# A change to a kernel

A Trainium2 kernel in Tile. Each change is traced through the code before it is run; then its result is given, and at the end why.

## The inputs

From the reference program:

~~~python
kernel_name = 'mk_decoder_postln_d1_seqx_r4_1c490b'
~~~

The reference program's inputs, by name, type and shape:

~~~text
x: float32 [16, 256, 512]
fside_S2_0: float32 [256]
ctx_2048: float32 [16, 256, 512]
L0_attn_w_norm: float32 [512]
L0_attn_W_in: float32 [2576, 512]
L0_attn_w_conv: float32 [1024, 1, 4]
L0_attn_dt_bias: float32 [16]
L0_attn_A_log: float32 [16]
L0_attn_W_h2i: float32 [1024, 16]
L0_attn_W_out: float32 [512, 1024]
L0_xattn_k: float32 [32, 512]
L0_ffn_W: float32 [512, 512]
L0_ffn_b: float32 [512]
L0_ffn_lora_A: float32 [8, 16, 512]
L0_ffn_lora_B: float32 [8, 512, 16]
L0_ffn_gate_w: float32 [8, 512]
L0_ffn_gate_b: float32 [8]
~~~

## The kernel

This version passes the check below.

~~~python
from contextlib import ExitStack
import concourse.bass as bass
import concourse.tile as tile
from concourse import mybir
from concourse.masks import make_identity
from concourse._compat import with_exitstack
F32 = mybir.dt.float32
AF = mybir.ActivationFunctionType
ALU = mybir.AluOpType
AX = mybir.AxisListType
PSUM = bass.MemoryType.PSUM
P = 128
B, S, D = 16, 256, 512
KD = D // P
NTOK = B * S
DI = 1024
NI = DI // P
H1, NST = 16, 16
HT = H1 * NST // P
HH = P // NST
RMS_EPS = 1.1920929e-07
LN_EPS = 1e-05
GT = 512
TT = GT // P
GB = GT // S
NH = 8
HX = S // NH
NL = D // P
NE, R = 8, 16
ER = NE * R
def layer_norm_stats(nc, pool, nhalf, src, tag):
    st = pool.tile([P, 6], F32, tag=f"st_{tag}", name=f"st_{tag}")
    nc.vector.bn_stats(st, src)
    mv = pool.tile([P, 2], F32, tag=f"mv_{tag}", name=f"mv_{tag}")
    nc.vector.bn_aggr(mv, st)
    ve = pool.tile([P, 1], F32, tag=f"ve_{tag}", name=f"ve_{tag}")
    nc.vector.tensor_scalar_add(ve, mv[:, 1:2], LN_EPS)
    rs = pool.tile([P, 1], F32, tag=f"rs_{tag}", name=f"rs_{tag}")
    nc.gpsimd.tensor_tensor(rs, ve, nhalf[:, 0:1], ALU.pow)
    return mv, rs
@with_exitstack
def decoder_kernel(
    ctx: ExitStack,
    tc: tile.TileContext,
    x,
    xT,
    ctxT,
    skip,
    toep,
    w_norm,
    Wxi,
    Wz,
    Wbc,
    WdtT,
    w_conv,
    dt_bias,
    A_log,
    Wh2iT,
    WoutT,
    WffnT,
    b_ffn,
    WglT,
    gate_b,
    loraB,
    out,
):
    nc = tc.nc
    const = ctx.enter_context(tc.tile_pool(name="const", bufs=1))
    ident = const.tile([P, P], F32, name="ident")
    make_identity(nc, ident)
    nhalf = const.tile([P, TT], F32, name="nhalf")
    nc.gpsimd.memset(nhalf, -0.5)
    ctx.enter_context(tc.manual_schedule())
    dram = ctx.enter_context(tc.tile_pool(name="dram", bufs=1, space=bass.MemoryType.DRAM))
    SH = S // P
    first = [dram.tile([B, P, D], F32, name=f"first{i}") for i in range(SH)]
    wp = ctx.enter_context(tc.tile_pool(name="w", bufs=1))
    big = ctx.enter_context(tc.tile_pool(name="big", bufs=2))
    q2 = ctx.enter_context(tc.tile_pool(name="q2", bufs=2))
    q3 = ctx.enter_context(tc.tile_pool(name="q3", bufs=3))
    ps_t = ctx.enter_context(tc.tile_pool(name="ps_t", bufs=2, space=PSUM))
    ps_s = ctx.enter_context(tc.tile_pool(name="ps_s", bufs=2, space=PSUM))
    def load_h(h):
        T = q2.tile([P, D], F32, tag="T", name="T")
        nc.sync.dma_start(T, toep[h])
        cT = q3.tile([P, NL, P], F32, tag="cT", name="cT")
        nc.sync.dma_start(cT, ctxT[h].rearrange("(c p) t -> p c t", p=P))
        return T, cT
    def load_v(h):
        vn = q3.tile([P, D], F32, tag="vn", name="vn", bufs=1)
        sh, hs = divmod(h, P // NH)
        nc.sync.dma_start(vn, first[sh][:, hs * NH : (hs + 1) * NH, :])
        return vn
    def turned_v(vn):
        tr = ps_t.tile([P, NL, P], F32, tag="tr", name="tr")
        for lc in range(NL):
            nc.tensor.transpose(tr[:, lc, :], vn[:, lc * P : (lc + 1) * P], ident)
        vT = q2.tile([P, NL, P], F32, tag="vT", name="vT")
        nc.scalar.copy(vT, tr)
        return vT
    def new_kv():
        return big.tile([P, NL, B, NH, NH], F32, tag="big", name="kv")
    def products(vT, cT, kv, mb):
        nc.vector.tensor_tensor(
            kv[:, mb],
            vT[:, mb].rearrange("p (b i) -> p b i", i=NH).unsqueeze(2)
            .to_broadcast([P, B, NH, NH]),
            cT[:, mb].rearrange("p (b j) -> p b j", j=NH).unsqueeze(3)
            .to_broadcast([P, B, NH, NH]),
            ALU.mult,
        )
    with ExitStack() as s1:
        w1 = s1.enter_context(tc.tile_pool(name="w1", bufs=1))
        xp = s1.enter_context(tc.tile_pool(name="x1", bufs=2 * TT))
        p1 = s1.enter_context(tc.tile_pool(name="p1", bufs=1))
        p2 = s1.enter_context(tc.tile_pool(name="p2", bufs=2))
        gp = s1.enter_context(tc.tile_pool(name="gp", bufs=NI))
        ps_mm = s1.enter_context(tc.tile_pool(name="ps_mm", bufs=4, space=PSUM))
        xg = x.rearrange("b (c p) d -> (b c) p d", p=P)
        xTg = xT.rearrange("(k p) n -> p k n", p=P)
        NG = NTOK // GT
        def load_x(g):
            xs = []
            for t in range(TT):
                xt = xp.tile([P, D], F32, tag="xt", name="xt")
                nc.sync.dma_start(xt, xg[g * TT + t])
                xs.append(xt)
            return xs
        xnT = p1.tile([P, KD, GT], F32, name="xnT")
        Xs = {
            "11": xnT[:, 0:2, 0:S],
            "12": xnT[:, 0:2, S:],
            "21": xnT[:, 2:4, 0:S],
            "22": xnT[:, 2:4, S:],
        }
        XT = p1.tile([P, 4, 2, S], F32, name="XT")
        for i in range(4):
            Xs[f"T{i + 1}"] = XT[:, i]
        def load_xT(g, queue):
            queue.dma_start(xnT, xTg[:, :, g * GT : (g + 1) * GT])
        A11, A12, A22, S3, S1, S2, S4 = range(7)
        def token_sums(eng):
            eng.tensor_tensor(Xs["T1"], Xs["12"], Xs["11"], ALU.subtract)
            eng.tensor_tensor(Xs["T2"], Xs["22"], Xs["T1"], ALU.subtract)
            eng.tensor_tensor(Xs["T3"], Xs["22"], Xs["12"], ALU.subtract)
            eng.tensor_tensor(Xs["T4"], Xs["21"], Xs["T2"], ALU.subtract)
        def weight_sums(eng, w, p):
            eng.tensor_tensor(w[:, p, S1], w[:, p, S3], w[:, p, A22], ALU.add)
            eng.tensor_tensor(w[:, p, S2], w[:, p, S1], w[:, p, A11], ALU.subtract)
            eng.tensor_tensor(w[:, p, S3], w[:, p, A11], w[:, p, S3], ALU.subtract)
            eng.tensor_tensor(w[:, p, S4], w[:, p, A12], w[:, p, S2], ALU.subtract)
        xs_next = load_x(0)
        wn = wp.tile([P, KD], F32, name="wn")
        nc.scalar.dma_start(wn, w_norm.rearrange("(k p) -> p k", p=P))
        load_xT(0, nc.scalar)
        w_xi = big.tile([P, NI // 2, 7, 2, P], F32, tag="big", name="w_xi")
        for p in range(NI // 2):
            nc.sync.dma_start(w_xi[:, p, 0:4], Wxi[:, p])
        wc = w1.tile([P, NI, 4], F32, name="wc")
        nc.scalar.dma_start(wc, w_conv.rearrange("(c p) o k -> p c (o k)", p=P))
        w_dt = w1.tile([P, KD, 2 * H1], F32, name="w_dt")
        nc.scalar.dma_start(w_dt, WdtT.rearrange("(k p) t -> p k t", p=P))
        dtb = w1.tile([P, H1], F32, name="dtb")
        nc.sync.dma_start(dtb, dt_bias.partition_broadcast(P))
        expA = w1.tile([P, H1], F32, name="expA")
        nc.sync.dma_start(expA, A_log.partition_broadcast(P))
        w_z = big.tile([P, NI // 2, 7, 2, P], F32, tag="big", name="w_z")
        for p in range(NI // 2):
            nc.sync.dma_start(w_z[:, p, 0:4], Wz[:, p])
        w_bc = w1.tile([P, 2, 7, 2, P], F32, name="w_bc")
        nc.sync.dma_start(w_bc[:, :, 0:4], Wbc)
        w_h = w1.tile([P, 2, P], F32, name="w_h")
        nc.gpsimd.memset(w_h, 0.0)
        for q in range(4):
            nc.sync.dma_start(
                w_h[32 * q : 32 * q + H1],
                Wh2iT.rearrange("h (cc q i) -> q h cc i", q=4, i=P)[q],
            )
        w_o = w1.tile([P, NI, D], F32, name="w_o")
        nc.sync.dma_start(w_o, WoutT.rearrange("(c p) d -> p c d", p=P))
        xis = [p1.tile([P, GB, S + 3], F32, name=f"xi{i}") for i in range(4)]
        for t in xis:
            nc.gpsimd.memset(t[:, :, 0:3], 0.0)
        mean = w1.tile([P, 2, NST], F32, name="mean")
        nc.gpsimd.memset(mean, 0.0)
        nc.gpsimd.memset(mean[0:64, 0, :], 1.0 / 64)
        nc.gpsimd.memset(mean[64:128, 1, :], 1.0 / 64)
        sel = w1.tile([P, HT, 4, 2 * H1], F32, name="sel")
        nc.gpsimd.memset(sel, 0.0)
        def bank():
            return ps_mm.tile([P, 512], F32, tag="mm", name="mm")
        def product(ps, w, p, a, b, start=False, stop=False, upon=False):
            for kc in range(2):
                nc.tensor.matmul(
                    ps,
                    w[:, p, a, kc, :],
                    Xs[b][:, kc, :],
                    start=start and kc == 0,
                    stop=stop and kc == 1,
                    skip_group_check=upon,
                )
        count = [0]
        def first_products(w, p):
            third = count[0] % 3 == 2
            count[0] += 1
            al, be = [
                ps_s.tile([P, 512], F32, tag="s", name="s") if third else bank() for _ in range(2)
            ]
            product(al[:, 0:S], w, p, A11, "11", start=True)
            product(al[:, S:], w, p, S2, "T2", stop=True)
            product(be[:, 0:S], w, p, S1, "T1", start=True)
            product(be[:, S:], w, p, S3, "T3", stop=True)
            return al, be
        def first_sums(al, be, to):
            u = p2.tile([P, S], F32, tag="u", name="u", bufs=3)
            nc.scalar.copy(u, al[:, 0:S])
            nc.vector.tensor_tensor(u, u, al[:, S:], ALU.add)
            nc.vector.tensor_tensor(to[3], u, be[:, S:], ALU.add)
            nc.vector.tensor_tensor(to[3], to[3], be[:, 0:S], ALU.add)
            return u
        def last_products(al, be, w, p):
            product(al[:, 0:S], w, p, A12, "21", upon=True)
            product(be[:, 0:S], w, p, S4, "22", upon=True)
            product(be[:, S:], w, p, A22, "T4", upon=True)
        def last_sums(al, be, u, to, func):
            nc.scalar.activation(to[0], al[:, 0:S], func)
            nc.vector.tensor_tensor(to[1], u, be[:, 0:S], ALU.add)
            nc.vector.tensor_tensor(to[2], u, be[:, S:], ALU.add)
        def rms(xs):
            ss = p2.tile([P, TT], F32, tag="ss", name="ss")
            for t in range(TT):
                sq = p2.tile([P, D], F32, tag="acc", name="sq", bufs=6)
                nc.scalar.activation(sq, xs[t], AF.Square, accum_out=ss[:, t : t + 1])
            ms = p2.tile([P, TT], F32, tag="ms", name="ms")
            nc.vector.tensor_scalar(ms, ss, 1.0 / D, RMS_EPS, ALU.mult, ALU.add)
            rstd = p2.tile([P, TT], F32, tag="rstd", name="rstd")
            nc.gpsimd.tensor_tensor(rstd, ms, nhalf, ALU.pow)
            return rstd
        def along_tokens(rstd):
            ps = ps_t.tile([P, GT], F32, tag="tr", name="rt")
            for t in range(TT):
                nc.tensor.matmul(
                    ps[:, t * P : (t + 1) * P],
                    rstd[:, t : t + 1].to_broadcast([P, P]),
                    ident,
                    start=True,
                    stop=True,
                )
            return ps
        def normed(rt):
            for kc in range(KD):
                nc.vector.scalar_tensor_tensor(
                    xnT[:, kc, :], xnT[:, kc, :], wn[:, kc : kc + 1], rt, ALU.mult, ALU.mult
                )
        bcs = [P, TT, H1]
        def dt_heads():
            d32 = ps_t.tile([P, P], F32, tag="tr", name="d32")
            for kc in range(KD):
                for q in range(TT):
                    nc.tensor.matmul(
                        d32[32 * q : 32 * (q + 1), :],
                        w_dt[:, kc, :],
                        xnT[:, kc, q * P : (q + 1) * P],
                        start=(kc == 0),
                        stop=(kc == KD - 1),
                    )
            dsb = p1.tile([P, P], F32, tag="dsb", name="dsb")
            nc.scalar.copy(dsb, d32)
            return dsb
        def widened(src, ht):
            wide = p2.tile([P, TT, HH, NST], F32, tag="wide", name="wide")
            nc.gpsimd.tensor_copy(
                wide,
                src[:, :, ht * HH : (ht + 1) * HH]
                .unsqueeze(3)
                .to_broadcast([P, TT, HH, NST]),
            )
            return wide
        def small(name):
            return p1.tile(bcs, F32, tag=name, name=name)
        def decays(dsb):
            dtok = ps_t.tile([P, TT, 2 * H1], F32, tag="tr", name="dtok")
            nc.tensor.transpose(dtok.rearrange("p t h -> p (t h)"), dsb, ident)
            dt, ab, e = small("dt"), small("ab"), small("e")
            nc.vector.tensor_tensor(
                dt, dtok[:, :, 0:H1], dtb.unsqueeze(1).to_broadcast(bcs), ALU.add
            )
            nc.vector.tensor_scalar(ab, dt, -1.0, None, ALU.mult)
            nc.vector.tensor_tensor(ab, ab, dt, ALU.max)
            nc.scalar.activation(e, ab, AF.Exp, scale=-1.0)
            yield
            u1, lg = small("u1"), small("lg")
            nc.vector.tensor_scalar_add(u1, e, 1.0)
            nc.scalar.activation(lg, u1, AF.Ln)
            yield
            same = small("same")
            nc.vector.tensor_scalar(same, u1, 1.0, None, ALU.is_equal)
            nc.vector.tensor_tensor(lg, lg, same, ALU.add)
            nc.vector.tensor_scalar_add(u1, u1, -1.0)
            nc.vector.tensor_tensor(u1, u1, same, ALU.add)
            nc.vector.reciprocal(u1, u1)
            nc.vector.tensor_tensor(lg, lg, u1, ALU.mult)
            nc.vector.tensor_tensor(lg, lg, e, ALU.mult)
            nc.vector.tensor_scalar(dt, dt, 0.0, None, ALU.max)
            nc.vector.tensor_tensor(dt, dt, lg, ALU.add)
            dA = small("dA")
            nc.vector.tensor_tensor(dA, dt, expA.unsqueeze(1).to_broadcast(bcs), ALU.mult)
            nc.scalar.activation(dA, dA, AF.Exp, scale=-1.0)
            dts[:] = [dt, dA]
            wides[:] = [widened(dt, 0), widened(dA, 0)]
            yield
        dts, wides = [], []
        def spread(wide):
            ps = ps_t.tile([P, GT], F32, tag="tr", name="bc")
            for t in range(TT):
                nc.tensor.transpose(
                    ps[:, t * P : (t + 1) * P],
                    wide[:, t].rearrange("p h n -> p (h n)"),
                    ident,
                )
            return ps
        for ht in range(HT):
            for q in range(4):
                nc.vector.tensor_reduce(
                    sel[:, ht, q, ht * HH : (ht + 1) * HH],
                    ident.rearrange("p (h n) -> p h n", n=NST),
                    AX.X,
                    ALU.add,
                )
        weight_sums(nc.vector, w_xi, 0)
        weight_sums(nc.vector, w_xi, 1)
        normed(along_tokens(rms(xs_next)))
        token_sums(nc.vector)
        weight_sums(nc.vector, w_xi, 2)
        weight_sums(nc.vector, w_xi, 3)
        nc.scalar.activation(expA, expA, AF.Exp)
        for p in range(NI // 2):
            weight_sums(nc.gpsimd, w_z, p)
        for p in range(2):
            weight_sums(nc.gpsimd, w_bc, p)
        heads = {}
        for g in range(NG):
            xs = xs_next
            more = g + 1 < NG
            if more:
                xs_next = load_x(g + 1)
            else:
                loaded = [load_h(0), load_h(1)]
            accs, zs, silus = [], [], []
            def places(kind, p):
                if kind == "x":
                    two = [t[:, :, 3:] for t in (xis[2 * p % 4], xis[2 * p % 4 + 1])]
                    return [t[:, b, :] for t in two for b in range(GB)]
                if kind == "z":
                    two = [gp.tile([P, GT], F32, tag="zs", name="zs") for _ in range(2)]
                    zs.extend(two)
                else:
                    two = [p2.tile([P, GT], F32, tag=kind, name=kind) for _ in range(2)]
                    (Bs if kind == "b" else Cs).extend(two)
                return [t[:, b * S : (b + 1) * S] for t in two for b in range(GB)]
            Bs, Cs = [], []
            def mixed(c):
                xi = xis[c % 4]
                acc = p2.tile([P, GB, S], F32, tag="acc", name="acc", bufs=6)
                nc.vector.tensor_scalar(acc, xi[:, :, 3:], wc[:, c, 3:4], None, ALU.mult)
                for k in range(2, -1, -1):
                    nc.vector.scalar_tensor_tensor(
                        acc, xi[:, :, k : k + S], wc[:, c, k : k + 1], acc, ALU.mult, ALU.add
                    )
                accs.append(acc)
                silus.append(acc)
            def head_means(ht):
                xm = ps_t.tile([P, GT], F32, tag="tr", name="xm")
                for q in range(4):
                    nc.tensor.matmul(
                        xm[32 * q : 32 * (q + 1), :],
                        mean.rearrange("p h n -> p (h n)"),
                        accs[4 * ht + q].rearrange("p b s -> p (b s)"),
                        start=True,
                        stop=True,
                    )
                m = p2.tile([P, GT], F32, tag="acc", name="m", bufs=6)
                nc.scalar.copy(m, xm)
                return m
            def states(ht, m, dtS, dAS):
                nc.vector.tensor_tensor(m, m, dtS, ALU.mult)
                nc.vector.tensor_tensor(Bs[ht], Bs[ht], m, ALU.mult)
                for b in range(GB):
                    one = Bs[ht][:, b * S : (b + 1) * S]
                    nc.vector.tensor_tensor_scan(
                        one, dAS[:, b * S : (b + 1) * S], one, 0.0, ALU.mult, ALU.add
                    )
            def outputs(ht):
                nc.vector.tensor_tensor(Bs[ht], Bs[ht], Cs[ht], ALU.mult)
            kinds = {"x": w_xi, "z": w_z, "b": w_bc, "c": w_bc}
            order = [("x", 0), ("z", 0), ("x", 1), ("x", 2), ("z", 1), ("x", 3)]
            if g == 0:
                order = [("x", 0), ("x", 1), ("z", 0), ("x", 2), ("z", 1), ("x", 3)]
            order += [("b", 0), ("c", 1), ("z", 2), ("z", 3)]
            before = None
            def finish_products():
                kind, p, al, be, u, to = before
                last_products(al, be, kinds[kind], p)
            def finish_sums():
                kind, p, al, be, u, to = before
                last_sums(al, be, u, to, AF.Silu if kind == "z" else AF.Copy)
                ready, silus[:] = silus[:], []
                for acc in ready:
                    nc.scalar.activation(acc, acc, AF.Silu)
                if kind == "x":
                    mixed(2 * p)
                    mixed(2 * p + 1)
                if kind == "z":
                    nc.scalar.activation(to[1], to[1], AF.Silu)
                    nc.scalar.activation(zs[2 * p + 1], zs[2 * p + 1], AF.Silu)
            for i, (kind, p) in enumerate(order):
                if i == 6:
                    ms = [head_means(0)]
                if i == 7:
                    spreads = [spread(w) for w in wides]
                    wides = [widened(d, 1) for d in dts]
                al, be = first_products(kinds[kind], p)
                if i == 8:
                    ms.append(head_means(1))
                    dtS = spread(wides[0])
                if i == 9:
                    yps = ps_t.tile([P, GT], F32, tag="tr", name="yps")
                    for ht in range(HT):
                        nc.tensor.matmul(
                            yps,
                            sel[:, ht].rearrange("p q h -> p (q h)"),
                            Bs[ht],
                            start=(ht == 0),
                            stop=(ht == HT - 1),
                        )
                if before is not None:
                    finish_products()
                if i == 8:
                    dAS = spread(wides[1])
                to = places(kind, p)
                u = first_sums(al, be, to)
                if before is not None:
                    finish_sums()
                if i == 7:
                    states(0, ms[0], *spreads)
                if i == 8:
                    outputs(0)
                    states(1, ms[1], dtS, dAS)
                    outputs(1)
                    if more:
                        rstd = rms(xs_next)
                if i == 9:
                    yT = p2.tile([P, GT], F32, tag="wide", name="yT")
                    nc.scalar.copy(yT, yps)
                before = (kind, p, al, be, u, to)
                if g == 0:
                    if i == 1:
                        parts = decays(dt_heads())
                    if 1 <= i <= 3:
                        next(parts)
            def spread_heads(cc):
                pss = []
                for q in range(4):
                    ps = bank()
                    nc.tensor.matmul(
                        ps,
                        w_h[32 * q : 32 * (q + 1), cc, :],
                        yT[32 * q : 32 * (q + 1), :],
                        start=True,
                        stop=True,
                    )
                    pss.append(ps)
                return pss
            def gated(cc, pss):
                for q in range(4):
                    z = zs[4 * cc + q]
                    nc.vector.tensor_tensor(z, z, pss[q], ALU.mult)
            finish_products()
            pss = spread_heads(0)
            finish_sums()
            gated(0, pss)
            gated(1, spread_heads(1))
            if more:
                load_xT(g + 1, nc.sync)
                rt = along_tokens(rstd)
            for n, t in enumerate(range(TT) if more else (0, 2, 1, 3)):
                ps = bank()
                for c in range(NI):
                    nc.tensor.matmul(
                        ps,
                        zs[c][:, t * P : (t + 1) * P],
                        w_o[:, c, :],
                        start=(c == 0),
                        stop=(c == NI - 1),
                    )
                    if not more and n == 3 and c == 3:
                        heads["vT"] = turned_v(heads["vn"].pop(0))
                        heads["vn"] = [load_v(1)]
                if not more and n == 3:
                    heads["kv"] = new_kv()
                    for mb in range(NL):
                        products(heads["vT"], loaded[0][1], heads["kv"], mb)
                if more and n == 1:
                    parts = decays(dt_heads())
                r = xs[t]
                nc.vector.scalar_tensor_tensor(r, r, 2.0, ps, ALU.mult, ALU.add)
                mv, rs = layer_norm_stats(nc, p2, nhalf, r, "a")
                nc.vector.tensor_scalar(r, r, mv[:, 0:1], rs, ALU.subtract, ALU.mult)
                bi, sh = divmod(g * TT + t, SH)
                nc.sync.dma_start(first[sh][bi], r)
                if more and n == 0:
                    normed(rt)
                    token_sums(nc.gpsimd)
                if more and n > 0:
                    next(parts)
                if not more and n == 1:
                    heads["vn"] = [load_v(0)]
                if g == 0 and n == 0:
                    skip_bc = wp.tile([P, S], F32, name="skip_bc")
                    nc.sync.dma_start(skip_bc, skip.partition_broadcast(P))
                    w_gl = wp.tile([P, KD, NE + ER], F32, name="w_gl")
                    nc.sync.dma_start(w_gl, WglT.rearrange("(k p) e -> p k e", p=P))
                    w_f = wp.tile([P, KD, D], F32, name="w_f")
                    nc.sync.dma_start(w_f, WffnT.rearrange("(k p) o -> p k o", p=P))
                    w_lb = wp.tile([ER, D], F32, name="w_lb")
                    nc.sync.dma_start(w_lb, loraB)
                    b_bc = wp.tile([P, D], F32, name="b_bc")
                    nc.sync.dma_start(b_bc, b_ffn.partition_broadcast(P))
                    gb_bc = wp.tile([P, NE], F32, name="gb_bc")
                    nc.sync.dma_start(gb_bc, gate_b.partition_broadcast(P))
                    tri = wp.tile([P, NE, NE], F32, name="tri")
                    nc.gpsimd.memset(tri, 0.0)
                    for e in range(1, NE):
                        nc.gpsimd.memset(tri[:, e, 0:e], 1.0)
                    share = wp.tile([P, P], F32, name="share")
                    nc.gpsimd.memset(share, 1.0 / D)
            if g == 1:
                for kc in range(KD):
                    own = w_f[:, kc, kc * P : (kc + 1) * P]
                    nc.vector.tensor_tensor(own, own, ident, ALU.add)
                for w, cols in ((w_f, D), (w_gl, NE + ER)):
                    ps = bank()
                    for kc in range(KD):
                        nc.tensor.matmul(
                            ps[:, 0:cols],
                            share,
                            w[:, kc, :],
                            start=(kc == 0),
                            stop=(kc == KD - 1),
                        )
                    for kc in range(KD):
                        nc.vector.tensor_tensor(
                            w[:, kc, :], w[:, kc, :], ps[:, 0:cols], ALU.subtract
                        )
    with ExitStack() as s2:
        p2 = s2.enter_context(tc.tile_pool(name="r2", bufs=2, reuse_waits="tile"))
        ps_y = s2.enter_context(
            tc.tile_pool(name="ps_y", bufs=2, space=PSUM, reuse_waits="tile")
        )
        full = [P, NL * B, NH]
        def skip_sums(h, vT, cT):
            cf = cT.rearrange("p c (b i) -> p (c b) i", i=NH)
            vf = vT.rearrange("p c (b i) -> p (c b) i", i=NH)
            sk = p2.tile(full, F32, tag="sk", name="sk")
            nc.gpsimd.tensor_tensor(
                sk,
                cf,
                skip_bc[:, h * NH : (h + 1) * NH].unsqueeze(1).to_broadcast(full),
                ALU.mult,
            )
            nc.gpsimd.tensor_tensor(sk, sk, vf, ALU.mult)
            ws = p2.tile([P, NL * B], F32, tag="ws", name="ws")
            nc.vector.tensor_reduce(ws, sk, AX.X, ALU.add)
            return ws
        def skip_and_residual(vT, cT, ws):
            cf = cT.rearrange("p c (b i) -> p (c b) i", i=NH)
            vf = vT.rearrange("p c (b i) -> p (c b) i", i=NH)
            o = p2.tile([P, NL, P], F32, tag="o", name="o")
            of = o.rearrange("p c (b i) -> p (c b) i", i=NH)
            nc.gpsimd.tensor_tensor(of, cf, ws.unsqueeze(2).to_broadcast(full), ALU.mult)
            nc.gpsimd.tensor_tensor(of, of, vf, ALU.add)
            return o
        def convolve(T, kv, lb):
            kvf = kv.rearrange("p c b j i -> p c (b j i)")
            y = ps_y.tile([P, 2, 512], F32, tag="y", name="y")
            for half in range(2):
                for mb in range(lb + 1):
                    nc.tensor.matmul(
                        y[:, half, :],
                        T[:, (lb - mb) * P : (lb - mb + 1) * P],
                        kvf[:, mb, half * 512 : (half + 1) * 512],
                        start=(mb == 0),
                        stop=(mb == lb),
                    )
            return y
        def contract(y, cT, red, lb):
            pr = p2.tile([P, P, NH], F32, tag="pr", name="pr")
            nc.vector.tensor_tensor(
                pr.rearrange("p (b j) i -> p b j i", j=NH),
                y.rearrange("p a (b j i) -> p (a b) j i", j=NH, i=NH),
                cT[:, lb].rearrange("p (b i) -> p b i", i=NH).unsqueeze(2)
                .to_broadcast([P, B, NH, NH]),
                ALU.mult,
            )
            nc.vector.tensor_reduce(red[:, lb], pr, AX.X, ALU.add)
        def centred_squares(src, total, tag):
            nm = p2.tile([P, 1], F32, tag=f"nm_{tag}", name=f"nm_{tag}")
            nc.gpsimd.tensor_scalar(nm, total, -1.0 / D, None, ALU.mult)
            sq = p2.tile([P, D], F32, tag="sq", name="sq")
            var = p2.tile([P, 1], F32, tag=f"var_{tag}", name=f"var_{tag}")
            nc.scalar.activation(sq, src, AF.Square, bias=nm, accum_out=var)
            rs = p2.tile([P, 1], F32, tag=f"rs_{tag}", name=f"rs_{tag}")
            nc.gpsimd.tensor_scalar(var, var, 1.0 / D, LN_EPS, ALU.mult, ALU.add)
            nc.gpsimd.tensor_tensor(rs, var, nhalf[:, 0:1], ALU.pow)
            return nm, rs
        def transposed(src):
            tr = ps_t.tile([P, KD, P], F32, tag="tr", name="tr")
            for kc in range(KD):
                nc.tensor.transpose(tr[:, kc, :], src[kc], ident)
            return tr
        def gates(gl, rs):
            lg = p2.tile([P, NE], F32, tag="lg", name="lg")
            nc.vector.scalar_tensor_tensor(lg, gl[:, 0:NE], rs, gb_bc, ALU.mult, ALU.add)
            nm = p2.tile([P, 1], F32, tag="nm", name="nm")
            nc.vector.tensor_reduce(nm, lg, AX.X, ALU.max, negate=True)
            ex = p2.tile([P, NE], F32, tag="ex", name="ex")
            nc.scalar.activation(ex, lg, AF.Exp, bias=nm)
            sq = [P, NE, NE]
            own = lg.unsqueeze(2).to_broadcast(sq)
            other = lg.unsqueeze(1).to_broadcast(sq)
            cmp = p2.tile([P, NE, 2, NE], F32, tag="cmp", name="cmp")
            nc.vector.tensor_tensor(cmp[:, :, 1, :], other, own, ALU.is_equal)
            nc.vector.tensor_tensor(cmp[:, :, 0, :], other, own, ALU.is_gt)
            nc.vector.tensor_tensor(cmp[:, :, 1, :], cmp[:, :, 1, :], tri, ALU.mult)
            rank = p2.tile([P, NE], F32, tag="rank", name="rank")
            nc.vector.tensor_reduce(rank, cmp, AX.XY, ALU.add)
            den = p2.tile([P, 1], F32, tag="den", name="den")
            nc.vector.scalar_tensor_tensor(
                ex, rank, 1.5, ex, ALU.is_lt, ALU.mult, accum_out=den
            )
            nc.vector.reciprocal(den, den)
            xa = p2.tile([P, NE, R], F32, tag="xa", name="xa")
            nc.vector.scalar_tensor_tensor(
                xa,
                gl[:, NE:].rearrange("p (e r) -> p e r", r=R),
                den,
                ex.unsqueeze(2).to_broadcast([P, NE, R]),
                ALU.mult,
                ALU.mult,
            )
            return xa
        def finish(h, base, rs):
            x3 = p2.tile([P, D], F32, tag="x3", name="x3")
            total = p2.tile([P, 1], F32, tag="sum_c", name="sum_c")
            nc.vector.scalar_tensor_tensor(
                x3, base, rs, b_bc, ALU.mult, ALU.add, accum_out=total
            )
            nm, rs = centred_squares(x3, total, "c")
            nb = p2.tile([P, 1], F32, tag="nb", name="nb")
            nc.gpsimd.tensor_tensor(nb, nm, rs, ALU.mult)
            res = p2.tile([P, D], F32, tag="res", name="res")
            nc.scalar.activation(res, x3, AF.Identity, bias=nb, scale=rs)
            nc.sync.dma_start(out[h * P : (h + 1) * P, :], res)
        vT_next, kv_next, vns = heads["vT"], heads["kv"], heads["vn"]
        ws_next = skip_sums(0, vT_next, loaded[0][1])
        last = None
        for h in range(HX + 1):
            on, nxt, ff = h < HX, h + 1 < HX, last is not None
            if on:
                (T, cT), vT, kv, ws = loaded[0], vT_next, kv_next, ws_next
                loaded = loaded[1:]
                if h + 2 < HX:
                    loaded.append(load_h(h + 2))
                red = p2.tile([P, NL, P], F32, tag="red", name="red")
                if nxt:
                    vT_next = turned_v(vns.pop(0))
                    if h + 2 < HX:
                        vns.append(load_v(h + 2))
                y = convolve(T, kv, 3)
            if ff:
                o_f, red_f, y0_f, cT_f = last
                contract(y0_f, cT_f, red_f, 0)
                nc.vector.tensor_tensor(o_f, o_f, red_f, ALU.add)
            if on:
                o = skip_and_residual(vT, cT, ws)
                if nxt:
                    cT_n = loaded[0][1]
                    kv_next = new_kv()
                    products(vT_next, cT_n, kv_next, 0)
                    products(vT_next, cT_n, kv_next, 1)
                contract(y, cT, red, 3)
            if ff:
                tr = transposed([o_f[:, lc, :] for lc in range(NL)])
                src = tr.rearrange("p c l -> p (c l)")
                sq = p2.tile([P, D], F32, tag="sq", name="sq")
                total = p2.tile([P, 1], F32, tag="sum_b", name="sum_b")
                nc.scalar.activation(sq, src, AF.Identity, accum_out=total)
                _, rs = centred_squares(src, total, "b")
                gl = ps_s.tile([P, NE + ER], F32, tag="s", name="gl")
                for kc in range(KD):
                    nc.tensor.matmul(
                        gl, o_f[:, kc, :], w_gl[:, kc, :], start=(kc == 0), stop=(kc == KD - 1)
                    )
            if on:
                y = convolve(T, kv, 2)
                if nxt:
                    products(vT_next, cT_n, kv_next, 2)
            if ff:
                xa = gates(gl, rs)
                base = ps_s.tile([P, D], F32, tag="s", name="base")
                for kc in range(KD):
                    nc.tensor.matmul(
                        base, o_f[:, kc, :], w_f[:, kc, :], start=(kc == 0), stop=False
                    )
            if on:
                contract(y, cT, red, 2)
                y = convolve(T, kv, 1)
            if nxt:
                products(vT_next, cT_n, kv_next, 3)
                ws_next = skip_sums(h + 1, vT_next, cT_n)
            if ff:
                xat = ps_s.tile([ER, P], F32, tag="s", name="xat")
                nc.tensor.transpose(xat, xa.rearrange("p e r -> p (e r)"), ident)
                xaT = p2.tile([ER, P], F32, tag="xaT", name="xaT")
                nc.scalar.copy(xaT, xat)
            if on:
                contract(y, cT, red, 1)
                y = convolve(T, kv, 0)
            if ff:
                nc.tensor.matmul(base, xaT, w_lb, start=False, stop=True)
                finish(h - 1, base, rs)
            last = (o, red, y, cT) if on else None
def kernel(**inputs):
    import numpy as np
    import concourse.bacc as bacc
    from concourse.bass_utils import run_bass_kernel_spmd
    a = {n: np.asarray(v) for n, v in inputs.items()}
    k = a["L0_xattn_k"]
    kpad = np.zeros((HX, P + D), k.dtype)
    kpad[:, P:] = k
    rows = np.arange(D)[None, :] - np.arange(P)[:, None]
    toep = kpad[:, np.where(rows < 0, 0, rows + P)]
    W_in = a["L0_attn_W_in"]
    def pairs(w):
        w = w.reshape(-1, 2, P, 2, 2, P).transpose(5, 0, 1, 3, 4, 2)
        return np.stack([w[:, :, 0, 0], w[:, :, 0, 1], w[:, :, 1, 1], w[:, :, 1, 0]], axis=2)
    lora_A = a["L0_ffn_lora_A"].reshape(ER, D)
    given = {
        "x": a["x"],
        "xT": a["x"].reshape(NTOK, D).T,
        "ctxT": a["ctx_2048"].reshape(B, HX, NH, D).transpose(1, 3, 0, 2).reshape(HX, D, P),
        "skip": a["fside_S2_0"],
        "toep": toep,
        "w_norm": a["L0_attn_w_norm"],
        "Wxi": pairs(W_in[DI : 2 * DI]),
        "Wz": pairs(W_in[0:DI]),
        "Wbc": pairs(W_in[2 * DI + H1 :]),
        "WdtT": W_in[2 * DI : 2 * DI + 2 * H1].T,
        "w_conv": a["L0_attn_w_conv"],
        "dt_bias": a["L0_attn_dt_bias"],
        "A_log": a["L0_attn_A_log"],
        "Wh2iT": a["L0_attn_W_h2i"].T,
        "WoutT": a["L0_attn_W_out"].T,
        "WffnT": a["L0_ffn_W"].T,
        "b_ffn": a["L0_ffn_b"],
        "WglT": np.concatenate([a["L0_ffn_gate_w"], lora_A], axis=0).T,
        "gate_b": a["L0_ffn_gate_b"],
        "loraB": a["L0_ffn_lora_B"].transpose(0, 2, 1).reshape(ER, D),
    }
    nc = bacc.Bacc("TRN2", target_bir_lowering=False, num_devices=1)
    arrays, args = {}, []
    for name, v in given.items():
        v = np.ascontiguousarray(v)
        arrays[f"in_{name}"] = v
        args.append(
            nc.dram_tensor(f"in_{name}", v.shape, mybir.dt.from_np(v.dtype), kind="ExternalInput").ap()
        )
    args.append(nc.dram_tensor("out_0", (NTOK, D), F32, kind="ExternalOutput").ap())
    with tile.TileContext(nc) as tc:
        decoder_kernel(tc, *args)
    r = run_bass_kernel_spmd(nc, [arrays], core_ids=[0])
    got = r.results[0]["out_0"].reshape(HX, B, NH, D)
    return np.ascontiguousarray(got.transpose(1, 0, 2, 3)).reshape(B, S, D)
~~~

## The check

Each version is built for the chip and then run in the instruction-level simulator with its race detector on. The run must end, and the outputs must be finite and agree with the reference within bounds. A version can fail by a data race, a semaphore race, a deadlock, NaN or inf, wrong values, a read of memory that it has not written, or a refusal by the build. The simulator fills memory that was never written with NaN and refuses most reads of bytes that still belong to an earlier tile. Tile gives a tile its slot at its first write; tiles of one tag take their slots in the order in which the code first writes them, while other ready work may be reordered; a deadlock over slots is found when the kernel is built.

## Change 1, to the kernel above

~~~diff
--- before.py
+++ after.py
@@ -80,12 +80,14 @@
     q3 = ctx.enter_context(tc.tile_pool(name="q3", bufs=3))
     ps_t = ctx.enter_context(tc.tile_pool(name="ps_t", bufs=2, space=PSUM))
     ps_s = ctx.enter_context(tc.tile_pool(name="ps_s", bufs=2, space=PSUM))
-    def load_h(h):
+    def load_T(h):
         T = q2.tile([P, D], F32, tag="T", name="T")
         nc.sync.dma_start(T, toep[h])
+        return T
+    def load_c(h):
         cT = q3.tile([P, NL, P], F32, tag="cT", name="cT")
         nc.sync.dma_start(cT, ctxT[h].rearrange("(c p) t -> p c t", p=P))
-        return T, cT
+        return cT
     def load_v(h):
         vn = q3.tile([P, D], F32, tag="vn", name="vn", bufs=1)
         sh, hs = divmod(h, P // NH)
@@ -327,12 +329,11 @@
                     AX.X,
                     ALU.add,
                 )
-        weight_sums(nc.vector, w_xi, 0)
-        weight_sums(nc.vector, w_xi, 1)
         normed(along_tokens(rms(xs_next)))
+        weight_sums(nc.gpsimd, w_xi, 0)
         token_sums(nc.vector)
-        weight_sums(nc.vector, w_xi, 2)
-        weight_sums(nc.vector, w_xi, 3)
+        for p in range(1, NI // 2):
+            weight_sums(nc.vector, w_xi, p)
         nc.scalar.activation(expA, expA, AF.Exp)
         for p in range(NI // 2):
             weight_sums(nc.gpsimd, w_z, p)
@@ -345,7 +346,7 @@
             if more:
                 xs_next = load_x(g + 1)
             else:
-                loaded = [load_h(0), load_h(1)]
+                Ts, cTs = [load_T(0), load_T(1)], [load_c(0), load_c(1)]
             accs, zs, silus = [], [], []
             def places(kind, p):
                 if kind == "x":
@@ -475,14 +476,13 @@
                 for q in range(4):
                     z = zs[4 * cc + q]
                     nc.vector.tensor_tensor(z, z, pss[q], ALU.mult)
+            pss = spread_heads(0)
             finish_products()
-            pss = spread_heads(0)
             finish_sums()
             gated(0, pss)
             gated(1, spread_heads(1))
             if more:
                 load_xT(g + 1, nc.sync)
-                rt = along_tokens(rstd)
             for n, t in enumerate(range(TT) if more else (0, 2, 1, 3)):
                 ps = bank()
                 for c in range(NI):
@@ -499,7 +499,7 @@
                 if not more and n == 3:
                     heads["kv"] = new_kv()
                     for mb in range(NL):
-                        products(heads["vT"], loaded[0][1], heads["kv"], mb)
+                        products(heads["vT"], cTs[0], heads["kv"], mb)
                 if more and n == 1:
                     parts = decays(dt_heads())
                 r = xs[t]
@@ -509,7 +509,7 @@
                 bi, sh = divmod(g * TT + t, SH)
                 nc.sync.dma_start(first[sh][bi], r)
                 if more and n == 0:
-                    normed(rt)
+                    normed(along_tokens(rstd))
                     token_sums(nc.gpsimd)
                 if more and n > 0:
                     next(parts)
@@ -662,20 +662,18 @@
             nc.scalar.activation(res, x3, AF.Identity, bias=nb, scale=rs)
             nc.sync.dma_start(out[h * P : (h + 1) * P, :], res)
         vT_next, kv_next, vns = heads["vT"], heads["kv"], heads["vn"]
-        ws_next = skip_sums(0, vT_next, loaded[0][1])
+        ws_next = skip_sums(0, vT_next, cTs[0])
         last = None
         for h in range(HX + 1):
             on, nxt, ff = h < HX, h + 1 < HX, last is not None
             if on:
-                (T, cT), vT, kv, ws = loaded[0], vT_next, kv_next, ws_next
-                loaded = loaded[1:]
-                if h + 2 < HX:
-                    loaded.append(load_h(h + 2))
+                T, cT, vT, kv, ws = Ts.pop(0), cTs.pop(0), vT_next, kv_next, ws_next
                 red = p2.tile([P, NL, P], F32, tag="red", name="red")
                 if nxt:
                     vT_next = turned_v(vns.pop(0))
                     if h + 2 < HX:
                         vns.append(load_v(h + 2))
+                        cTs.append(load_c(h + 2))
                 y = convolve(T, kv, 3)
             if ff:
                 o_f, red_f, y0_f, cT_f = last
@@ -684,7 +682,7 @@
             if on:
                 o = skip_and_residual(vT, cT, ws)
                 if nxt:
-                    cT_n = loaded[0][1]
+                    cT_n = cTs[0]
                     kv_next = new_kv()
                     products(vT_next, cT_n, kv_next, 0)
                     products(vT_next, cT_n, kv_next, 1)
@@ -726,6 +724,8 @@
             if on:
                 contract(y, cT, red, 1)
                 y = convolve(T, kv, 0)
+                if h + 2 < HX:
+                    Ts.append(load_T(h + 2))
             if ff:
                 nc.tensor.matmul(base, xaT, w_lb, start=False, stop=True)
                 finish(h - 1, base, rs)
~~~

### Trace

**Step 1. The diff, hunk by hunk.**
- `load_h` splits into `load_T` (tag "T", 2 slots) and `load_c` (tag "cT", 3 slots).
- `weight_sums` of `w_xi` pair 0 moves to GpSimd, after `normed`. Pairs 1 to 3 stay on VectorE, after `token_sums`.
- The last group loads T0, T1, c0, c1 into `Ts` and `cTs`.
- `spread_heads(0)` (four tiles of tag "mm", PSUM, 4 slots) moves before `finish_products()`.
- `along_tokens(rstd)` (tag "tr", 2 slots) moves into `n == 0`, after the first output matmuls.
- `products` and `skip_sums` take `cTs[0]`.
- The head loop pops both lists. `load_c(h + 2)` follows `load_v(h + 2)`, and `load_T(h + 2)` follows `convolve(T, kv, 0)`.

**Step 2. Names and list contents.** Before h=0, `Ts` is [T0,T1] and `cTs` is [c0,c1]. At h=0 the pops leave [T1] and [c1], and the appends give [T1,T2] and [c1,c2]. `cT_n = cTs[0]` is c1, as wanted. At h=15, c15 is popped, c17 is appended and `cTs[0]` is c16. At h=30 nothing is appended and `cTs[0]` is c31. At h=31 the lists end empty and `nxt` is false. At h=32 `on` is false. No printed use of `loaded` remains.

**Step 3. Slots of T and cT.** T(h+2) reuses the slot of T(h). Its last reader is `convolve(T, kv, 0)`, written directly before the load, so the tile release covers it. c(h+2) reuses the slot of c(h-1), whose last reader is `contract(y0_f, cT_f, red_f, 0)`. Does the Sync queue block something this contract needs? It needs y from the previous trip's last convolve and c(h-1), both issued earlier. In the same queue `load_v(h + 2)` waits only for `turned_v` of the preceding vn. The output DMA of `finish(h-1)` stands behind `load_T(h+2)`, which waits for TensorE's lb=0 convolve. That convolve needs a y slot freed by `contract(y, cT, red, 2)`, which needs no output DMA of this trip. No cycle forms here.

**Step 4. Weight sums on GpSimd.** The operands are `w[:, 0, S1]` and its fellows, all SBUF fp32, and add and subtract already run on GpSimd for `w_z`. Does S3 get overwritten too soon? S1 and S2 are formed before `w[:, p, S3] = A11 - S3`, in the same order as before. The first TensorE read of pair 0 comes later in the code and follows a tracked write. GpSimd first computes the `rstd` pow inside `rms`, which needs only ScalarE and VectorE results, so there is no cycle.

**Step 5. `along_tokens(rstd)`.** `rstd` is written at i=8, and its tag gets no further tile before this read. The "tr" tile needs a free slot: `yps` is released by `nc.scalar.copy(yT, yps)`, and the older dtS and dAS by `states(1, ...)`. All of these precede it. `normed` still precedes `token_sums` and the `dt_heads()` at n=1. This is sound.

**Step 6. Which banks are held at the end of a group.** `third = count[0] % 3 == 2` selects "s". Group 0 uses counts 0 to 9. At i=8 the count is 8, which takes "s". At i=9 the count is 9 and 9 % 3 = 0, so `al` and `be` of ("z", 3) come from `bank()`, tag "mm". After the loop `before` holds them: `first_products` and `first_sums` have used them, while `last_products` and `last_sums` have not.

Number the "mm" tiles of group 0. The counts using "mm" are 0,1,3,4,6,7,9, two tiles each, so 14 tiles, numbers 0 to 13. The i=9 pair is tiles 12 and 13. Tiles 10 and 11 (i=7) finish in the i=8 trip.

**Step 7. The moved call.** `spread_heads(0)` opens tiles 14, 15, 16 and 17, and all four stay live until `gated(0, pss)`. With 4 slots, tiles 14 and 15 take those of 10 and 11. Tiles 16 and 17 need the slots of 12 and 13. The release of 12 depends on all its accessors:
- `product(al[:, 0:S], w, p, A12, "21", upon=True)` on TensorE;
- `nc.scalar.activation(to[0], al[:, 0:S], func)` on ScalarE.

The release of 13 likewise depends on the `S4` and `A22` matmuls and on VectorE's reads.

**Step 8. Was this already so before?** In the passing order those TensorE matmuls are issued first. `spread_heads(0)` then stalls at q=2 while ScalarE and VectorE perform `finish_sums`, whose matmuls are already behind, so the wait ends. In the new order TensorE meets the q=2 matmul first. It waits for release 12, which needs the A12 matmul written later on the same TensorE stream. The Trainium skill's TensorE page says MATMULs start and complete in program order and that only LDWEIGHTS is pulled ahead, so the chip cannot step around it.

**Step 9. Could the scheduler step around it?** `last_products` writes tiles that already have slots, so a free scheduler could issue it while tile 16 lacks a slot. The kernel enters `tc.manual_schedule()` before all this work and interleaves by hand, with generator yields in `decays` and `finish_products` placed between `spread` calls. That points to keeping each engine's written order. Its exact behaviour is not printed, and this is the remaining doubt. Under written order the cycle is closed: tile 16, release 12, A12 matmul, tile 16.

**Step 10. Other groups.** Group 1 ends at count 19, and 19 % 3 = 1, so "mm" again and the same cycle. Group 2 ends at count 29, and 29 % 3 = 2, so "s", which escapes. Group 0 meets the fault first.

**Step 11. Weighing.** The load split, the GpSimd sums and the later `along_tokens` hold. The moved `spread_heads(0)` asks for four "mm" slots while two belong to tiles whose last matmuls stand behind it on TensorE. With written order kept, that is certain and does not depend on timing. The forecast is a deadlock over PSUM slots, found at the build in group 0.

Verdict before the run: it deadlocks (chance of passing: 12 in 100).

### Result

The version deadlocked.

~~~text
DeadlockException: Deadlock detected!
Tile mm_661 (needed by I-662, InstMatmult from kernel.py::466) is waiting for a slot of tag 'mm' (without tag= or offset=, a tile's tag is its name) of pool 'ps_mm' (bufs=4); all of that tag's slots are held by mm_624, mm_625, mm_657, mm_659.
If the tiles on a line above must be live at the same time, raise bufs= for their tag or give some of them another tag.
  line 779, in kernel: with tile.TileContext(nc) as tc:
~~~

## Trying a fix

Steps 6 to 8 found this fault. The message's holders mm_624 and mm_625 are the i=9 pair, tiles 12 and 13; mm_657 and mm_659 are 14 and 15; mm_661 is tile 16, the q=2 bank of `spread_heads(0)`. In the patch `finish_products()` again precedes that call.

~~~diff
--- before.py
+++ after.py
@@ -477,6 +477,6 @@
                     z = zs[4 * cc + q]
                     nc.vector.tensor_tensor(z, z, pss[q], ALU.mult)
+            finish_products()
             pss = spread_heads(0)
-            finish_products()
             finish_sums()
             gated(0, pss)
~~~

TensorE issues the A12, S4 and A22 matmuls before it asks for tile 16, so only `finish_sums()` on ScalarE and VectorE stands between that request and the slots of 12 and 13. The remaining risk is a second fault hidden by the early build stop: the later `along_tokens(rstd)`, or `load_T(h + 2)` ahead of the output DMA. The slot counts of "tr", "T" and "cT" close for both, so a pass is expected. Chance of passing: 93 in 100.

The patched version passed the check.

The build now finishes and the check passes, so the deadlock was the order of the two calls; the patched version was not run on a chip. The patch cures the fault. It gives up the early start of `spread_heads(0)` and keeps the rest of the change, whose hunks no run tested alone. Issuing only the q=0 and q=1 matmuls before `finish_products()` would be another place to mend, untested.

## Why change 1 failed

The deciding rule is that a tile waits for a free slot of its tag, and a slot comes free only when every access to its tile is done. The message states the wait for a slot; the counts come from the code. Change 1 put the A12, S4 and A22 matmuls behind the q=2 matmul on TensorE. With the written order kept, the q=2 matmul waits for a slot that only work behind it can free.

On a chip. The build stops while the instructions are being ordered, so no program exists and nothing reaches a chip.

The trace in hindsight. The forecast was right. Steps 6 to 8 decided it, and their counts hold.

Step 3 is false in "waits only for `turned_v`": `load_v` also reads `first[sh]`, which `nc.sync.dma_start(first[sh][bi], r)` writes. Step 4 is false in "needs only ScalarE and VectorE results": the pow also reads `nhalf`, set by `nc.gpsimd.memset`. Step 7 names two entries under "all its accessors"; the A11 and S2 products and the `first_sums` reads also touch that tile. Step 1 says that pairs 1 to 3 "stay" after `token_sums`; pair 1 stood before `normed` until this change. None of these changes the outcome.

Step 9 left a doubt about `manual_schedule`. The result settles it for this kernel: the later matmuls were not moved ahead to free a slot.

To carry over. When a call that opens several tiles of a tag is moved ahead of the instructions that finish older tiles of that tag, under `tc.manual_schedule()`, count the slots still held at that point, including which tag a rotating choice such as `count[0] % 3` gives the last open pair. Too few free slots is not yet a deadlock, since the passing order also waits at q=2; it becomes one where freeing the slot needs an instruction that itself stands behind the wait.
